# Prologue of the fused attention and gated-FFN kernel: constant loading and the Vector engine's start-up synchronisation

A Trainium2 kernel in raw Bass, reviewed for correctness before it was run.

## The reference

~~~python
import numpy as np
import jax
import jax.numpy as jnp
def _softmax(x, axis=-1):
    return jax.nn.softmax(x, axis=axis)
def _gelu(x):
    return jax.nn.gelu(x, approximate=True)
def _silu(x):
    return jax.nn.silu(x)
def _sigmoid(x):
    return jax.nn.sigmoid(x)
def _layernorm(x, axis=-1, eps=1e-05):
    m = jnp.mean(x, axis=axis, keepdims=True)
    v = jnp.var(x, axis=axis, keepdims=True)
    return (x - m) / jnp.sqrt(v + eps)
def _scatter_add(tgt, idx, src, axis=0):
    return tgt.at[idx].add(src)
def _segment_sum(src, seg, n):
    return jax.ops.segment_sum(src, seg, n)
kernel_name = 'mk_recurrent_d1_jaxref_r8_a4db24'
def setup_inputs(seed: int=0):
    np.random.seed(seed)
    _w = jnp.asarray
    def _L0_attn_setup():
        import jax, jax.numpy as jnp
        import numpy as np
        MAX_WAVELENGTH = 10000.0
        NEG_INF = -1000000000.0
        def apply_rope(x):
            S, D = (x.shape[1], x.shape[-1])
            inv_freq = 1.0 / MAX_WAVELENGTH ** (jnp.arange(0, D, 2, dtype=jnp.float32) / D)
            t = jnp.arange(S, dtype=jnp.float32)[:, None] * inv_freq[None, :]
            emb = jnp.concatenate([t, t], axis=-1)
            cos = jnp.cos(emb)[None, :, None, :].astype(x.dtype)
            sin = jnp.sin(emb)[None, :, None, :].astype(x.dtype)
            x1, x2 = jnp.split(x, 2, axis=-1)
            rotated = jnp.concatenate([-x2, x1], axis=-1)
            return x * cos + rotated * sin
        key = jax.random.key(seed)
        k1, k2, k3 = jax.random.split(key, 3)
        B, S, dim = (2, 256, 128)
        x = jax.random.normal(k1, (B, S, dim), dtype=jnp.float32)
        w_qkv = jax.random.normal(k2, (dim, 3 * dim), dtype=jnp.float32) * dim ** (-0.5)
        w_proj = jax.random.normal(k3, (dim, dim), dtype=jnp.float32) * dim ** (-0.5)
        b_proj = jnp.zeros((dim,), dtype=jnp.float32)
        return {'x': x, 'w_qkv': w_qkv, 'w_proj': w_proj, 'b_proj': b_proj}
    _L0_attn_in = _L0_attn_setup()
    def _L0_ffn_setup():
        import jax, jax.numpy as jnp
        import numpy as np
        DIM = 128
        HIDDEN = 384
        SCALE = 1.0 / 127.0
        def _dequant(w_int, dtype):
            return w_int.astype(dtype) * jnp.asarray(SCALE, dtype)
        key = jax.random.key(seed)
        k_x, k_g, k_u, k_d = jax.random.split(key, 4)
        x = jax.random.normal(k_x, (4, 256, DIM), dtype=jnp.float32)
        w_gate = jax.random.randint(k_g, (HIDDEN, DIM), -127, 128, dtype=jnp.int32)
        w_up = jax.random.randint(k_u, (HIDDEN, DIM), -127, 128, dtype=jnp.int32)
        w_down = jax.random.randint(k_d, (DIM, HIDDEN), -127, 128, dtype=jnp.int32)
        return {'x': x, 'w_gate': w_gate, 'w_up': w_up, 'w_down': w_down}
    _L0_ffn_in = _L0_ffn_setup()
    _d = {'L0_attn_x': _L0_attn_in['x'], 'L0_attn_w_qkv': _L0_attn_in['w_qkv'], 'L0_attn_w_proj': _L0_attn_in['w_proj'], 'L0_attn_b_proj': _L0_attn_in['b_proj'], 'L0_ffn_w_gate': _L0_ffn_in['w_gate'], 'L0_ffn_w_up': _L0_ffn_in['w_up'], 'L0_ffn_w_down': _L0_ffn_in['w_down']}
    _x0 = _d['L0_attn_x']
    _d['L0_attn_x'] = jax.random.normal(jax.random.fold_in(jax.random.key(seed), 1), (8, 512, 128), dtype=_x0.dtype)
    del _x0
    return _d
def reference(L0_attn_x, L0_attn_w_qkv, L0_attn_w_proj, L0_attn_b_proj, L0_ffn_w_gate, L0_ffn_w_up, L0_ffn_w_down):
    def _L0_attn_ref(x, w_qkv, w_proj, b_proj):
        import jax, jax.numpy as jnp
        import numpy as np
        MAX_WAVELENGTH = 10000.0
        NEG_INF = -1000000000.0
        def apply_rope(x):
            S, D = (x.shape[1], x.shape[-1])
            inv_freq = 1.0 / MAX_WAVELENGTH ** (jnp.arange(0, D, 2, dtype=jnp.float32) / D)
            t = jnp.arange(S, dtype=jnp.float32)[:, None] * inv_freq[None, :]
            emb = jnp.concatenate([t, t], axis=-1)
            cos = jnp.cos(emb)[None, :, None, :].astype(x.dtype)
            sin = jnp.sin(emb)[None, :, None, :].astype(x.dtype)
            x1, x2 = jnp.split(x, 2, axis=-1)
            rotated = jnp.concatenate([-x2, x1], axis=-1)
            return x * cos + rotated * sin
        B, S, dim = x.shape
        heads = 16
        head_dim = dim // heads
        scale = head_dim ** (-0.5)
        qkv = x @ w_qkv
        qkv = qkv.reshape(B, S, 3, heads, head_dim)
        Q, K, V = (qkv[:, :, 0], qkv[:, :, 1], qkv[:, :, 2])
        Q = apply_rope(Q)
        K = apply_rope(K)
        attn = jnp.einsum('bqhd,bkhd->bhqk', Q, K) * scale
        causal = jnp.tril(jnp.ones((S, S), dtype=bool))[None, None]
        attn = jnp.where(causal, attn, jnp.asarray(NEG_INF, attn.dtype))
        attn = jax.nn.softmax(attn, axis=-1)
        out = jnp.einsum('bhqk,bkhd->bqhd', attn, V).reshape(B, S, dim)
        return out @ w_proj + b_proj
    def _L0_ffn_ref(x, w_gate, w_up, w_down):
        import jax, jax.numpy as jnp
        import numpy as np
        DIM = 128
        HIDDEN = 384
        SCALE = 1.0 / 127.0
        def _dequant(w_int, dtype):
            return w_int.astype(dtype) * jnp.asarray(SCALE, dtype)
        wg = _dequant(w_gate, x.dtype)
        wu = _dequant(w_up, x.dtype)
        wd = _dequant(w_down, x.dtype)
        gate = jnp.einsum('bsd,hd->bsh', x, wg)
        up = jnp.einsum('bsd,hd->bsh', x, wu)
        h = jax.nn.silu(gate) * up
        return jnp.einsum('bsh,dh->bsd', h, wd)
    x = L0_attn_x
    xn = _layernorm(x, axis=-1)
    s = _L0_attn_ref(xn, L0_attn_w_qkv, L0_attn_w_proj, L0_attn_b_proj)
    g = _silu(_L0_ffn_ref(xn, L0_ffn_w_gate, L0_ffn_w_up, L0_ffn_w_down))
    x = x + s * g
    return x
_drawn_inputs = setup_inputs
def setup_inputs(seed=0):
    import zlib
    import numpy as np
    out = dict(_drawn_inputs(seed))
    spreads = {'L0_attn_b_proj': (0.0, 0.1)}
    factors = {}
    for name, (base, spread) in spreads.items():
        noise = np.random.default_rng([zlib.crc32(name.encode()), seed]).standard_normal(out[name].shape)
        drawn = base * np.exp(spread * noise) if base else spread * noise
        out[name] = jnp.asarray(drawn.astype(out[name].dtype))
    for name, factor in factors.items():
        out[name] = (out[name] * factor).astype(out[name].dtype)
    return out
~~~

## The kernel before

This version deadlocked:

~~~text
DeadlockException: Deadlock detected!
simulate(): machine quiescent with 19 timeline(s) still parked — deadlock:
  core 0 I-1167: parked on SemWait { wait: SyncWait { sync_type: semaphore, id: 115, ant_name: Some("tp_done"), wait_mode: sem_ge_imm, wait_value: Some(1), wait_reg: None }, receive_overhead_ns: 8 }
  core 0 I-1169: parked on DeviceAcquire { device: Engine { engine: Activation, component: WAIT_STAGE }, role: OTHER, parts: DeviceParts { mask: 65535, mode: 0 } }
  core 0 I-1171: parked on DeviceAcquire { device: Engine { engine: Activation, component: WAIT_STAGE }, role: OTHER, parts: DeviceParts { mask: 65535, mode: 0 } }
  core 0 I-1173: parked on DeviceAcquire { device: Engine { engine: Activation, component: WAIT_STAGE }, role: OTHER, parts: DeviceParts { mask: 65535, mode: 0 } }
  core 0 I-1175: parked on DeviceAcquire { device: Engine { engine: Activation, component: WAIT_STAGE }, role: OTHER, parts: DeviceParts { mask: 65535, mode: 0 } }
  core 0 I-1177: parked on DeviceAcquire { device: Engine { engine: Activation, component: WAIT_STAGE }, role: OTHER, parts: DeviceParts { mask: 65535, mode: 0 } }
  core 0 I-1179: parked on DeviceAcquire { device: Engine { engine: Activation, component: WAIT_STAGE }, role: OTHER, parts: DeviceParts { mask: 65535, mode: 0 } }
  core 0 I-1181: parked on DeviceAcquire { device: Engine { engine: Activation, component: WAIT_STAGE }, role: OTHER, parts: DeviceParts { mask: 65535, mode: 0 } }
[cut]
~~~

~~~python
import concourse.bass as bass
from concourse import mybir
from contextlib import ExitStack
B, S, D = 8, 512, 128
H, DH = 16, 8
HID = 384
P = 128
TB = S // P
NT = B * TB
HC = HID // P
GH = 4
NG = H // GH
GROUPS = B * NG
NPROD = 6
ROWS = NPROD * DH
SHIFT_ROW = ROWS
SHIFTS = 3
MASK_ROW = 64
HALF = P // 2
PAIRS = ("hml", "hm", "h")
TILES = 10
RING = 3
M_BANK, O_BANK, X_BANK = 3, 6, 7
EPS = 1e-5
MASKED = -1.0e9
def wait(eng, sem, value):
    if isinstance(value, int) and value <= 0:
        return
    eng.wait_ge(sem, value)
def wait_apart(eng, sem, value, met, met_value):
    if not isinstance(value, int):
        value = eng.to_reg(value)
    eng.wait_ge(met, met_value)
    wait(eng, sem, value)
def exists(b, g):
    return not isinstance(b, int) or 0 <= NG * b + g < GROUPS
def attn_ffn_block(nc, x, w_qkv, w_proj, b_proj, w_gate, w_up, w_down,
                   cos_t, sin_t, ident_f, ident_h, fixed_rows, zero_rows, scratch, out):
    fp32 = mybir.dt.float32
    bf16 = mybir.dt.bfloat16
    i32 = mybir.dt.int32
    ALU = mybir.AluOpType
    ACT = mybir.ActivationFunctionType
    AX = mybir.AxisListType
    SCALE = float(DH) ** -0.5
    x_v = x.rearrange("b (t p) d -> p (b t) d", p=P)
    out_v = out.rearrange("b (t p) d -> p (b t) d", p=P)
    ctx = ExitStack()
    with ctx:
        def sb(name, shape, dt=fp32):
            return ctx.enter_context(nc.sbuf_tensor(name, shape, dt))
        def sem(name):
            return ctx.enter_context(nc.semaphore(name))
        cosT, sinT = sb("cosT", [P, S]), sb("sinT", [P, S])
        idf, idh = sb("idf", [P, P]), sb("idh", [P, P], bf16)
        wqkv, wqk = sb("wqkv", [P, 3 * D]), sb("wqk", [P, 2, D])
        wp, bias = sb("wp", [P, D]), sb("bias", [P, D])
        wgT, wuT, wdT = sb("wgT", [P, HC, P]), sb("wuT", [P, HC, P]), sb("wdT", [P, HC, P])
        x_all = sb("x_all", [P, NT, D])
        gate_all = sb("gate_all", [P, NT, D])
        v_all = sb("v_all", [P, NT, D])
        stats, t6 = sb("stats", [P, NT, 6]), sb("t6", [P, 5, NT])
        mean, rstd = sb("mean", [P, NT]), sb("rstd", [P, NT])
        xnT = sb("xnT", [P, S])
        thf = sb("thf", [P, S])
        ropc, rops, roped, rest = (sb("ropc", [P, 2, S]), sb("rops", [P, 2, S]),
                                   sb("roped", [P, 2, S]), sb("rest", [P, 2, S]))
        parts = sb("parts", [P, 2, 2, 3, S], bf16)
        QA, QH, KA = (sb(name, [P, NG, GH, S], bf16) for name in ("QA", "QH", "KA"))
        PT = sb("PT", [P, 2, GH, 1280])
        Vb = sb("Vb", [P, TB, 2, GH, 2, 32])
        rmax, nmax = sb("rmax", [P, 2, GH, TB]), sb("nmax", [P, 3, GH * TB])
        msp, mT = sb("msp", [P, 8, GH * TB], bf16), sb("mT", [3 * GH * TB, 2, P], bf16)
        OS, rl, AN, AT = sb("OS", [P, S]), sb("rl", [P, TB, 8]), sb("AN", [P, TB, D]), sb("AT", [P, S])
        sS, fo = sb("sS", [P, TB, D]), sb("fo", [P, TB, D])
        pt_flat = PT[:, :, :, :].rearrange("p a h c -> p (a h c)")
        xn = pt_flat[:, 0:S].rearrange("p (t d) -> p t d", d=D)
        wi = pt_flat[:, S:S + 3 * HID].bitcast(i32).rearrange("p (w c k) -> p w c k", w=3, c=HC)
        wf = pt_flat[:, S + 3 * HID:S + 6 * HID].rearrange("p (w c k) -> p w c k", w=3, c=HC)
        fo1 = S + 6 * HID
        th, ups, t1, hT = (pt_flat[:, fo1 + i * HC * S:fo1 + (i + 1) * HC * S].rearrange("p (c s) -> p c s", c=HC)
                           for i in range(4))
        bank = [ctx.enter_context(nc.psum_tensor(f"bank{i}", [P, S], fp32)) for i in range(8)]
        idf_in, consts_in, wi_in, x_in = sem("idf_in"), sem("consts_in"), sem("wi_in"), [sem(f"x_in{i}") for i in range(4)]
        dve_prep, pool_prep = sem("dve_prep"), sem("pool_prep")
        var_ready, std_ready, xn_ready = sem("var_ready"), sem("std_ready"), sem("xn_ready")
        wf_ready, wT_done, wT_ready = sem("wf_ready"), sem("wT_done"), sem("wT_ready")
        tp_done, xnT_ready = sem("tp_done"), sem("xnT_ready")
        gate_done, up_done, th_ready, up_copied, t1_ready, h_ready = (
            sem("gate_done"), sem("up_done"), sem("th_ready"), sem("up_copied"), sem("t1_ready"), sem("h_ready"))
        down_done, thf_ready, g_stored = sem("down_done"), sem("thf_ready"), sem("g_stored")
        q_done, k_done, v_done, v_stored = sem("q_done"), sem("k_done"), sem("v_done"), sem("v_stored")
        q_roped, k_roped, roped_ready = sem("q_roped"), sem("k_roped"), sem("roped_ready")
        hi_ready, rest_ready, mid_ready, lo_ready = (
            sem("hi_ready"), sem("rest_ready"), sem("mid_ready"), sem("lo_ready"))
        parts_written, fixed_in, zeros_in = sem("parts_written"), sem("fixed_in"), sem("zeros_in")
        aug_in = [sem(f"aug_in{i}") for i in range(NG)]
        shift_in = [sem("shift_in0"), sem("shift_in1")]
        e_done, exp_done, m_done, red_done = sem("e_done"), sem("exp_done"), sem("m_done"), sem("red_done")
        masked, pv_done, o_copied, vb_ready = sem("masked"), sem("pv_done"), sem("o_copied"), sem("vb_ready")
        shift_chain, msp_ready, mt_done, mt_copied = (
            sem("shift_chain"), sem("msp_ready"), sem("mt_done"), sem("mt_copied"))
        tr_done, rl_ready, norm_ready, ant_done, at_copied = (
            sem("tr_done"), sem("rl_ready"), sem("norm_ready"), sem("ant_done"), sem("at_copied"))
        proj_done, s_ready, sg_ready, f_ready, out_written = (
            sem("proj_done"), sem("s_ready"), sem("sg_ready"), sem("f_ready"), sem("out_written"))
        block = ctx.enter_context(nc.Block())
        def at_parity(t, b):
            return t[:, b % 2] if isinstance(b, int) else t[:, bass.ds(b % 2, 1)].rearrange("p o q a s -> p (o q) a s")
        def exp_blocks(k):
            if k < 4:
                return [(0, k, 0)]
            if k < 8:
                return [(0, k - 4, 1), (384, k - 4, 3)]
            return [(0, 2 * (k - 8), 2), (256, 2 * (k - 8) + 1, 2)]
        def max_blocks(k):
            pair, r = divmod(k, 5)
            if r < 2:
                return [(0, 2 * pair + r, 3)]
            if r < 4:
                return [(0, 2 * pair + r - 2, 2), (384, 2 * pair + r - 2, 0)]
            return [(0, 2 * pair, 1), (256, 2 * pair + 1, 1)]
        def freed(b, g, k):
            tile = TILES * (g % NG) + k
            return b * (TILES * NG) + TILES * g + k + (0 if tile == 0 else 1 - RING)
        def ring(g, k):
            return (TILES * (g % NG) + k) % RING
        KEY_COL = {0: 0, 1: 512, 3: 896, 2: 1024}
        def attention_steps(eng, step, tail=lambda: None):
            step(-1, 2)
            tail()
            step(-1, 3)
            for g in range(2 * NG):
                step(g // NG, g % NG)
            with eng.Fori(2, B - 1) as b:
                for g in range(NG):
                    step(b, g)
            for g in range(NG):
                step(B - 1, g)
            for g in range(3):
                step(B, g)
        @block.sync
        def _(sp):
            def load_x(i):
                sp.dma_start(x_all[:, 8 * i:8 * i + 8, :], x_v[:, 8 * i:8 * i + 8, :]).then_inc(x_in[i], 16)
            sp.dma_start(wi[:, 0, :, :], w_gate.rearrange("(c p) k -> p c k", p=P)).then_inc(wi_in, 16)
            sp.dma_start(wi[:, 1, :, :], w_up.rearrange("(c p) k -> p c k", p=P)).then_inc(wi_in, 16)
            sp.dma_start(wi[:, 2, :, :], w_down.rearrange("p (c k) -> p c k", c=HC)).then_inc(wi_in, 16)
            for i in range(4):
                load_x(i)
            for i, dst in enumerate((QA, QH, KA)):
                sp.dma_start(dst[SHIFT_ROW:P, :, :, :].rearrange("p g h s -> p (g h) s"),
                             fixed_rows[i].rearrange("p (o s) -> p o s", o=1)
                             .broadcast_to([P - SHIFT_ROW, NG * GH, S])).then_inc(fixed_in, 16)
            sp.dma_start(scratch[:, 0, SHIFT_ROW:SHIFT_ROW + SHIFTS, :, :].rearrange("b r h s -> b r (h s)"),
                         zero_rows.rearrange("(o r) n -> o r n", o=1).broadcast_to([B, SHIFTS, H * S])).then_inc(zeros_in, 16)
            def write_parts(b):
                wait_apart(sp, parts_written, b * 96, wi_in, 48)
                wait_apart(sp, lo_ready, b + 1, wi_in, 48)
                row = 0
                for n, names in enumerate(PAIRS):
                    m = len(names)
                    dst_q = scratch[b, 0, row:row + m * DH].rearrange("(a d) h t -> (d h) a t", a=m)
                    dst_k = scratch[b, 1, row:row + m * DH].rearrange("(a d) h t -> (d h) a t", a=m)
                    sp.dma_start(dst_q, at_parity(parts, b)[:, 0, 0:m, :]).then_inc(parts_written, 16)
                    sp.dma_start(dst_k, at_parity(parts, b)[:, 1, n:n + 1, :].broadcast_to([P, m, S])).then_inc(parts_written, 16)
                    row += m * DH
            def load_aug(b, g):
                if not exists(b, g):
                    return
                bb, slot = b + g // NG, g % NG
                first = (slot // 2) * 8 + slot % 2
                wait_apart(sp, e_done, b * (TILES * NG) + TILES * (g - NG + 1), wi_in, 48)
                for side, dst, rows in ((0, QA, ROWS + SHIFTS), (1, KA, ROWS), (0, QH, ROWS)):
                    sp.dma_start(dst[0:rows, slot, :, :],
                                 scratch[bb, side, 0:rows, first:first + 7:2, :]).then_inc(aug_in[slot], 16)
            def step(b, g):
                if not isinstance(b, int) or b >= 0:
                    load_aug(b, g + 3)
                if exists(b, g + 1):
                    gn = g + 1
                    wait_apart(sp, mt_copied, b * NG + gn + 1, wi_in, 48)
                    wait_apart(sp, e_done, b * (TILES * NG) + TILES * (gn - NG + 1), wi_in, 48)
                    for part in range(3):
                        sp.dma_start(QA[SHIFT_ROW + part:SHIFT_ROW + part + 1, gn % NG, :, :]
                                     .rearrange("o h (i q) -> o (h i) q", q=P),
                                     mT[16 * part:16 * part + 16, gn % 2, :]).then_inc(shift_in[gn % 2], 16)
                if isinstance(b, int) and b == 0 and g == 0:
                    sp.wait_ge(parts_written, 96 * B)
                if g == 0 and (not isinstance(b, int) or b >= 2):
                    store(b - 2)
            def store(b):
                wait_apart(sp, f_ready, b + 1, wi_in, 48)
                sp.dma_start(out_v[:, bass.ds(b * TB, TB), :], fo[:, :, :]).then_inc(out_written, 16)
            write_parts(0)
            sp.wait_ge(parts_written, 96)
            sp.wait_ge(fixed_in, 48)
            sp.wait_ge(zeros_in, 16)
            for g in range(3):
                load_aug(0, g)
            with sp.Fori(1, B - 1) as b:
                write_parts(b)
            attention_steps(sp, step, lambda: write_parts(B - 1))
            store(B - 1)
            wait(sp, out_written, 16 * B)
        @block.gpsimd
        def _(pool):
            nc.gpsimd.memset(Vb[:, :, :, :, :, :], 0.0).then_inc(pool_prep, 1)
            pool.wait_ge(pool_prep, 1)
            nc.gpsimd.memset(msp[:, 3:8, :], 0.0).then_inc(pool_prep, 1)
            for gl in range(2):
                nc.gpsimd.memset(Vb[:, :, :, :, gl, 16 * gl + DH:16 * gl + 2 * DH], 1.0).then_inc(pool_prep, 1)
            def hidden(b):
                for c in range(HC):
                    wait(pool, t1_ready, b * HC + c + 1)
                    wait(pool, up_copied, b * HC + c + 1)
                    if c == 0:
                        wait(pool, down_done, b)
                    nc.gpsimd.tensor_tensor(hT[:, c, :], t1[:, c, :], ups[:, c, :], ALU.mult).then_inc(h_ready, 1)
            def low_parts(b):
                wait(pool, mid_ready, b + 1)
                nc.gpsimd.tensor_tensor(at_parity(parts, b)[:, :, 2, :], rest[:, :, :],
                                        at_parity(parts, b)[:, :, 1, :],
                                        ALU.subtract).then_inc(lo_ready, 1)
            hidden(0)
            hidden(1)
            low_parts(0)
            with pool.Fori(2, B) as b:
                hidden(b)
                low_parts(b - 1)
            def tail():
                low_parts(B - 1)
            def shift_parts(b, g):
                wait_apart(pool, mt_done, b * NG + g, pool_prep, 4)
                wait_apart(pool, red_done, b * (TILES * NG) + TILES * (g + 1), pool_prep, 4)
                flat = rmax[:, g % 2, :, :].rearrange("p h i -> p (h i)")
                for stage in range(5):
                    if stage == 0:
                        ins = nc.gpsimd.tensor_scalar(nmax[:, 0, :], flat, -1.0, None, ALU.mult)
                    elif stage == 1:
                        ins = nc.gpsimd.tensor_copy(msp[:, 0, :], nmax[:, 0, :])
                    elif stage == 2:
                        ins = nc.gpsimd.tensor_tensor(nmax[:, 1, :], nmax[:, 0, :], msp[:, 0, :], ALU.subtract)
                    elif stage == 3:
                        ins = nc.gpsimd.tensor_copy(msp[:, 1, :], nmax[:, 1, :])
                    else:
                        ins = nc.gpsimd.tensor_tensor(msp[:, 2, :], nmax[:, 1, :], msp[:, 1, :], ALU.subtract)
                    if stage < 4:
                        ins.then_inc(shift_chain, 1)
                        wait_apart(pool, shift_chain, b * (4 * NG) + 4 * g + stage + 1, pool_prep, 4)
                    else:
                        ins.then_inc(msp_ready, 1)
            def step(b, g):
                if g % 2 == 0 and exists(b, g):
                    half = g // 2
                    wait(pool, pv_done, b * (4 * NG) + 4 * (g - 2))
                    wait(pool, v_stored, B)
                    wait(pool, pool_prep, 4)
                    for gl in range(2):
                        src = v_all[:, bass.ds(b * TB, TB), :].rearrange(
                            "p t (f c a d) -> p t f c a d", f=2, c=GH, a=2)[:, :, half, :, gl, :]
                        nc.gpsimd.tensor_copy(Vb[:, :, half, :, gl, 16 * gl:16 * gl + DH], src).then_inc(vb_ready, 1)
                if exists(b, g):
                    par = g % 2
                    for j, after in ((0, 4), (1, 8), (3, 8), (2, 10)):
                        wait_apart(pool, exp_done, b * (TILES * NG) + TILES * g + after, pool_prep, 4)
                        blk = PT[:, par, :, KEY_COL[j]:KEY_COL[j] + P]
                        nc.gpsimd.affine_select(out=blk, in_=blk, compare_op=ALU.is_ge, fill=0.0, base=0,
                                                pattern=[[0, GH], [1, P]],
                                                channel_multiplier=-1).then_inc(masked, 1)
                if exists(b, g + 2):
                    shift_parts(b, g + 2)
                if g == 3 and (not isinstance(b, int) or 1 <= b < B):
                    finish(b - 1)
            def finish(b):
                wait(pool, s_ready, b + 1)
                pool.wait_ge(g_stored, B)
                wait(pool, out_written, b * 16)
                nc.gpsimd.tensor_tensor(sS[:, :, :], sS[:, :, :], gate_all[:, bass.ds(b * TB, TB), :],
                                        ALU.mult).then_inc(sg_ready, 1)
                wait(pool, sg_ready, b + 1)
                nc.gpsimd.tensor_tensor(fo[:, :, :], sS[:, :, :], x_all[:, bass.ds(b * TB, TB), :],
                                        ALU.add).then_inc(f_ready, 1)
            attention_steps(pool, step, tail)
            finish(B - 1)
        @block.scalar
        def _(act):
            act.dma_start(idf[:, :], ident_f).then_inc(idf_in, 16)
            for dst, src in ((wqkv[:, :], w_qkv), (wp[:, :], w_proj),
                             (bias[:, :], b_proj.rearrange("(o d) -> o d", o=1).broadcast_to([P, D])),
                             (cosT[:, :], cos_t), (sinT[:, :], sin_t), (idh[:, :], ident_h)):
                act.dma_start(dst, src).then_inc(consts_in, 16)
            act.wait_ge(var_ready, 1)
            first = rstd[:, 0:2 * TB]
            nc.scalar.activation(first, first, ACT.Sqrt).then_inc(std_ready, 1)
            for w, dst in enumerate((wgT, wuT, wdT)):
                act.wait_ge(wT_done, w + 1)
                nc.scalar.activation(dst[:, :, :].rearrange("p c k -> p (c k)"), bank[2 + w][:, 0:HID],
                                     ACT.Copy, scale=0.5 if w == 2 else 1.0).then_inc(wT_ready, 1)
            def normed(b):
                wait(act, tp_done, b + 1)
                wait(act, v_done, b)
                nc.scalar.activation(xnT[:, :], bank[0][:, :], ACT.Copy).then_inc(xnT_ready, 1)
            def outer_tanh(b):
                wait(act, down_done, b + 1)
                wait(act, g_stored, b)
                nc.scalar.activation(thf[:, :], bank[1][:, :], ACT.Tanh, scale=0.5).then_inc(thf_ready, 1)
            def chunk(b, c):
                wait(act, gate_done, b * HC + c + 1)
                wait(act, t1_ready, (b - 1) * HC + c + 1)
                nc.scalar.activation(th[:, c, :], bank[2 + 2 * c][:, :], ACT.Tanh, scale=0.5).then_inc(th_ready, 1)
                wait(act, up_done, b * HC + c + 1)
                wait(act, h_ready, (b - 1) * HC + c + 1)
                nc.scalar.activation(ups[:, c, :], bank[3 + 2 * c][:, :], ACT.Copy).then_inc(up_copied, 1)
            def high_parts(b):
                wait(act, roped_ready, b + 1)
                wait(act, parts_written, (b - 1) * 96)
                nc.scalar.activation(at_parity(parts, b)[:, :, 0, :], roped[:, :, :], ACT.Copy).then_inc(hi_ready, 1)
            def mid_parts(b):
                wait(act, rest_ready, b + 1)
                nc.scalar.activation(at_parity(parts, b)[:, :, 1, :], rest[:, :, :], ACT.Copy).then_inc(mid_ready, 1)
            def store_v(b):
                wait(act, v_done, b + 1)
                nc.scalar.activation(v_all[:, bass.ds(b * TB, TB), :].rearrange("p t d -> p (t d)"),
                                     bank[4][:, :], ACT.Copy).then_inc(v_stored, 1)
            def batch(b, first):
                normed(b)
                if first:
                    others = rstd[:, 2 * TB:NT]
                    act.wait_ge(var_ready, 2)
                    nc.scalar.activation(others, others, ACT.Sqrt).then_inc(std_ready, 1)
                else:
                    outer_tanh(b - 1)
                chunk(b, 0)
                if not first:
                    high_parts(b - 1)
                chunk(b, 1)
                if not first:
                    mid_parts(b - 1)
                chunk(b, 2)
                store_v(b)
            batch(0, True)
            batch(1, False)
            batch(2, False)
            with act.Fori(3, B) as b:
                batch(b, False)
            def tail():
                high_parts(B - 1)
                mid_parts(B - 1)
                outer_tanh(B - 1)
            def copy_shift(b, g):
                wait(act, mt_done, b * NG + g + 1)
                wait(act, shift_in[g % 2], b * 96 + 48 * ((g - 2) // 2 + 1))
                nc.scalar.activation(mT[:, g % 2, :], bank[X_BANK][0:3 * GH * TB, 0:P // 2].bitcast(bf16),
                                     ACT.Copy).then_inc(mt_copied, 1)
            def copy_o(b, half):
                wait(act, pv_done, b * (4 * NG) + 8 * half + 8)
                wait(act, tr_done, b * 2 + half)
                nc.scalar.activation(OS[:, :], bank[O_BANK][:, :], ACT.Copy).then_inc(o_copied, 1)
            def step(b, g):
                for k in range(TILES):
                    if exists(b, g):
                        n = b * (TILES * NG) + TILES * g + k
                        wait(act, e_done, n + 1)
                        if k == 0:
                            wait(act, pv_done, b * (4 * NG) + 4 * (g - 1))
                        src = bank[ring(g, k)][:, :]
                        if k < 4:
                            dst = PT[:, g % 2, k, 0:512]
                        elif k < 8:
                            dst = PT[:, g % 2, k - 4, 512:1024]
                        else:
                            dst = PT[:, g % 2, 2 * (k - 8):2 * (k - 8) + 2, 1024:1280]
                            src = src.rearrange("p (h q) -> p h q", h=2)
                        nc.scalar.activation(dst, src, ACT.Exp, scale=SCALE).then_inc(exp_done, 1)
                    if k == 4 and exists(b, g + 1):
                        copy_shift(b, g + 1)
                    if k == 7 and g == 2 and (not isinstance(b, int) or b >= 1):
                        wait(act, ant_done, b)
                        wait(act, proj_done, b - 1)
                        nc.scalar.activation(AT[:, :], bank[X_BANK][:, :], ACT.Copy).then_inc(at_copied, 1)
                if g == 0 and (not isinstance(b, int) or b >= 1):
                    copy_o(b - 1, 1)
                if g == 2 and exists(b, g) and (not isinstance(b, int) or b >= 0):
                    copy_o(b, 0)
            attention_steps(act, step, tail)
        @block.vector
        def _(dve):
            dve.wait_ge(wi_in, 48)
            for w in range(3):
                nc.vector.tensor_scalar(wf[:, w, :, :], wi[:, w, :, :], 1.0 / 127.0, None,
                                        ALU.mult).then_inc(wf_ready, 1)
            n = [0]
            def link(ins):
                n[0] += 1
                ins.then_inc(dve_prep, 1)
                dve.wait_ge(dve_prep, n[0])
            def statistics(first, last):
                for i in range(first // 2, last // 2):
                    dve.wait_ge(x_in[i], 16)
                    with dve.Fori(2 * i, 2 * i + 2) as b:
                        for u in range(TB):
                            nc.vector.bn_stats(stats[:, b * TB + u, :], x_all[:, b * TB + u, :]).then_inc(dve_prep, 1)
                n[0] += (last - first) * TB
                dve.wait_ge(dve_prep, n[0])
                r = slice(first * TB, last * TB)
                me, se, mo, so = (stats[:, r, i] for i in (1, 2, 4, 5))
                nc.vector.tensor_tensor(t6[:, 0, r], me, mo, ALU.add).then_inc(dve_prep, 1)
                nc.vector.tensor_tensor(t6[:, 1, r], me, mo, ALU.subtract).then_inc(dve_prep, 1)
                nc.vector.tensor_tensor(t6[:, 2, r], se, so, ALU.add).then_inc(dve_prep, 1)
                n[0] += 3
                dve.wait_ge(dve_prep, n[0])
                nc.vector.tensor_scalar(mean[:, r], t6[:, 0, r], 0.5, None, ALU.mult).then_inc(dve_prep, 1)
                nc.vector.tensor_tensor(t6[:, 3, r], t6[:, 1, r], t6[:, 1, r], ALU.mult).then_inc(dve_prep, 1)
                nc.vector.tensor_scalar(t6[:, 4, r], t6[:, 2, r], 1.0 / D, EPS, ALU.mult,
                                        ALU.add).then_inc(dve_prep, 1)
                n[0] += 3
                dve.wait_ge(dve_prep, n[0])
                nc.vector.scalar_tensor_tensor(out=rstd[:, r], in0=t6[:, 3, r], scalar=0.25, in1=t6[:, 4, r],
                                               op0=ALU.mult, op1=ALU.add).then_inc(var_ready, 1)
            def invert(first, last, count):
                dve.wait_ge(std_ready, count)
                link(nc.vector.reciprocal(rstd[:, first * TB:last * TB], rstd[:, first * TB:last * TB]))
            statistics(0, 2)
            dve.wait_ge(consts_in, 7 * 16)
            for i in range(2):
                nc.vector.tensor_copy(wqk[:, i, :].rearrange("p (d h) -> p d h", d=DH),
                                      wqkv[:, i * D:(i + 1) * D].rearrange("p (h d) -> p d h", d=DH)
                                      ).then_inc(wf_ready, 1)
            link(nc.vector.tensor_scalar(wp[:, :], wp[:, :], 0.5, None, ALU.mult))
            link(nc.vector.tensor_scalar(bias[:, :], bias[:, :], 0.5, None, ALU.mult))
            invert(0, 2, 1)
            def normalise_in(b):
                wait(dve, tp_done, b)
                for u in range(TB):
                    last = nc.vector.tensor_scalar(xn[:, u, :], x_all[:, b * TB + u, :],
                                                   mean[:, bass.ds(b * TB + u, 1)],
                                                   rstd[:, bass.ds(b * TB + u, 1)], ALU.subtract, ALU.mult)
                last.then_inc(xn_ready, 1)
            def outer_gate(b):
                wait(dve, thf_ready, b + 1)
                nc.vector.scalar_tensor_tensor(out=gate_all[:, bass.ds(b * TB, TB), :].rearrange("p t d -> p (t d)"),
                                               in0=thf[:, :], scalar=1.0, in1=bank[1][:, :],
                                               op0=ALU.add, op1=ALU.mult).then_inc(g_stored, 1)
            def gate(b, c):
                wait(dve, th_ready, b * HC + c + 1)
                wait(dve, h_ready, (b - 1) * HC + c + 1)
                nc.vector.scalar_tensor_tensor(out=t1[:, c, :], in0=th[:, c, :], scalar=1.0, in1=bank[2 + 2 * c][:, :],
                                               op0=ALU.add, op1=ALU.mult).then_inc(t1_ready, 1)
            def rest_of(b):
                wait(dve, hi_ready, b + 1)
                wait(dve, lo_ready, b)
                nc.vector.tensor_tensor(rest[:, :, :], roped[:, :, :], at_parity(parts, b)[:, :, 0, :],
                                        ALU.subtract).then_inc(rest_ready, 1)
            def rope(b):
                for i, (done, roped_sem) in enumerate(((q_done, q_roped), (k_done, k_roped))):
                    wait(dve, done, b + 1)
                    if i == 0:
                        wait(dve, roped_ready, b)
                    nc.vector.tensor_tensor(ropc[:, i, :], bank[2 + i][:, :], cosT[:, :],
                                            ALU.mult).then_inc(roped_sem, 1)
                    nc.vector.tensor_tensor(rops[0:64, i, :], bank[2 + i][64:128, :], sinT[64:128, :],
                                            ALU.mult).then_inc(roped_sem, 1)
                    nc.vector.tensor_tensor(rops[64:128, i, :], bank[2 + i][0:64, :], sinT[0:64, :],
                                            ALU.mult).then_inc(roped_sem, 1)
                wait(dve, q_roped, b * 3 + 3)
                wait(dve, k_roped, b * 3 + 3)
                wait(dve, rest_ready, b)
                nc.vector.tensor_tensor(roped[:, :, :], ropc[:, :, :], rops[:, :, :],
                                        ALU.add).then_inc(roped_ready, 1)
            def batch(b, first, last=False):
                if not first:
                    outer_gate(b - 1)
                if not last:
                    normalise_in(b + 1)
                gate(b, 0)
                if not first:
                    rest_of(b - 1)
                gate(b, 1)
                gate(b, 2)
                rope(b)
            normalise_in(0)
            statistics(2, B)
            invert(2, B, 2)
            batch(0, True)
            batch(1, False)
            with dve.Fori(2, B - 1) as b:
                batch(b, False)
            batch(B - 1, False, True)
            def tail():
                rest_of(B - 1)
                outer_gate(B - 1)
            def normalise(b, half):
                wait(dve, tr_done, b * 2 + half + 1)
                v = bank[X_BANK][:, :].rearrange("p (t e w) -> p t e w", t=TB, w=2 * DH)
                nc.vector.reciprocal(rl[:, :, :], v[:, :, :, DH]).then_inc(rl_ready, 1)
                wait(dve, rl_ready, b * 2 + half + 1)
                wait(dve, ant_done, b)
                nc.vector.tensor_tensor(AN[:, :, 64 * half:64 * half + 64].rearrange("p t (e d) -> p t e d", d=DH),
                                        v[:, :, :, 0:DH],
                                        rl[:, :, :].rearrange("p t (e o) -> p t e o", o=1).broadcast_to([P, TB, 8, DH]),
                                        ALU.mult).then_inc(norm_ready, 1)
            def projected(b):
                wait(dve, proj_done, b + 1)
                wait(dve, f_ready, b)
                nc.vector.tensor_tensor(sS[:, :, :], bank[X_BANK][:, :].rearrange("p (t d) -> p t d", t=TB),
                                        bias[:, :].rearrange("p (o d) -> p o d", o=1).broadcast_to([P, TB, D]),
                                        ALU.add).then_inc(s_ready, 1)
            def step(b, g):
                later = not isinstance(b, int)
                for k in range(TILES):
                    if exists(b, g + 2):
                        n = b * (TILES * NG) + TILES * (g + 2) + k
                        wait(dve, m_done, n + 1)
                        if k == 0:
                            wait(dve, msp_ready, b * NG + g + 1)
                        src = bank[M_BANK + ring(g + 2, k)]
                        blocks = max_blocks(k)
                        if blocks[0][2] == 1:
                            last = nc.vector.tensor_reduce(rmax[:, g % 2, blocks[0][1]:blocks[0][1] + 2, 1],
                                                           src[:, :].rearrange("p (h q) -> p h q", h=2), AX.X, ALU.max)
                        else:
                            for col, h, i in blocks:
                                last = nc.vector.tensor_reduce(rmax[:, g % 2, h, i:i + 1], src[:, col:col + P * (i + 1)],
                                                               AX.X, ALU.max)
                        last.then_inc(red_done, 1)
                    if k == 6 and g == 1 and (later or b >= 1):
                        normalise(b - 1, 1)
                    if k == 6 and g == 3 and exists(b, g):
                        normalise(b, 0)
                    if k == 9 and g == 2 and (later or b >= 1):
                        projected(b - 1)
            attention_steps(dve, step, tail)
        @block.tensor
        def _(pe):
            pe.wait_ge(idf_in, 16)
            pe.wait_ge(wf_ready, 3)
            for w in range(3):
                for c in range(HC):
                    last = nc.tensor.transpose(bank[2 + w][:, c * P:(c + 1) * P], wf[:, w, c, :], idf[:, :])
                last.then_inc(wT_done, 1)
            pe.wait_ge(wT_ready, 3)
            pe.wait_ge(consts_in, 6 * 16)
            pe.wait_ge(wf_ready, 5)
            def transpose_in(b):
                wait(pe, xn_ready, b + 1)
                wait(pe, xnT_ready, b)
                for u in range(TB):
                    last = nc.tensor.transpose(bank[0][:, u * P:(u + 1) * P], xn[:, u, :], idf[:, :])
                last.then_inc(tp_done, 1)
            def down(b):
                wait(pe, h_ready, (b + 1) * HC)
                wait(pe, g_stored, b)
                for u in range(TB):
                    for c in range(HC):
                        last = nc.tensor.matmul(bank[1][:, u * P:(u + 1) * P], hT[:, c, u * P:(u + 1) * P],
                                                wdT[:, c, :], start=(c == 0), stop=(c == HC - 1))
                last.then_inc(down_done, 1)
            def products(b):
                wait(pe, xnT_ready, b + 1)
                free_gate = ((q_roped, b * 3), (v_stored, b), (t1_ready, b * HC))
                free_up = ((k_roped, b * 3), (up_copied, (b - 1) * HC + 2), (up_copied, b * HC))
                for c in range(HC):
                    wait(pe, *free_gate[c])
                    nc.tensor.matmul(bank[2 + 2 * c][:, :], wgT[:, c, :], xnT[:, :], start=True,
                                     stop=True).then_inc(gate_done, 1)
                    wait(pe, *free_up[c])
                    nc.tensor.matmul(bank[3 + 2 * c][:, :], wuT[:, c, :], xnT[:, :], start=True,
                                     stop=True).then_inc(up_done, 1)
                wait(pe, t1_ready, b * HC + 1)
                nc.tensor.matmul(bank[2][:, :], wqk[:, 0, :], xnT[:, :], start=True, stop=True).then_inc(q_done, 1)
                wait(pe, up_copied, b * HC + 1)
                nc.tensor.matmul(bank[3][:, :], wqk[:, 1, :], xnT[:, :], start=True, stop=True).then_inc(k_done, 1)
                wait(pe, t1_ready, b * HC + 2)
                for u in range(TB):
                    last = nc.tensor.matmul(bank[4][:, u * P:(u + 1) * P], xnT[:, u * P:(u + 1) * P],
                                            wqkv[:, 2 * D:3 * D], start=True, stop=True)
                last.then_inc(v_done, 1)
            transpose_in(0)
            products(0)
            transpose_in(1)
            down(0)
            products(1)
            with pe.Fori(2, B) as b:
                transpose_in(b)
                down(b - 1)
                products(b)
            down(B - 1)
            def tail():
                pe.wait_ge(g_stored, B)
            def exp_tile(b, g, k):
                wait(pe, exp_done, freed(b, g, k))
                if k == 0:
                    wait(pe, shift_in[g % 2], b * 96 + 48 * (g // 2 + 1))
                for col, h, j in exp_blocks(k):
                    last = nc.tensor.matmul(bank[ring(g, k)][:, col:col + S - P * j],
                                            KA[0:MASK_ROW, g, h, P * j:P * (j + 1)], QA[0:MASK_ROW, g, h, P * j:S],
                                            start=True, stop=True)
                last.then_inc(e_done, 1)
            def max_tile(b, g, k):
                wait(pe, red_done, freed(b, g, k))
                slot = g % NG
                if k == 0:
                    wait(pe, aug_in[slot], (b + g // NG) * 48 + 48)
                for col, h, i in max_blocks(k):
                    dst, tokens = bank[M_BANK + ring(g, k)], slice(P * i, P * (i + 1))
                    if i > 0:
                        nc.tensor.matmul(dst[:, col:col + P * i], QA[0:MASK_ROW, slot, h, tokens],
                                         KA[0:MASK_ROW, slot, h, 0:P * i], start=True, stop=True)
                    for side, start in ((QA, P * i), (QH, P * i + HALF)):
                        last = nc.tensor.matmul(dst[:, col + start:col + start + HALF], side[:, slot, h, tokens],
                                                KA[:, slot, h, start:start + HALF], start=True, stop=True)
                last.then_inc(m_done, 1)
            def values(b, g, piece):
                j = (0, 1, 3, 2)[piece]
                gg = g % NG
                half, gl = gg // 2, gg % 2
                wait(pe, masked, b * (4 * NG) + 4 * g + piece + 1)
                if piece == 0 and gl == 0:
                    halves = b * 2 + g // 2
                    wait(pe, vb_ready, halves * 2 + 2)
                    wait(pe, o_copied, halves)
                for c in range(GH):
                    last = nc.tensor.matmul(bank[O_BANK][32 * c:32 * c + 32, P * j:S], Vb[:, j, half, c, gl, :],
                                            PT[:, gg % 2, c, KEY_COL[j]:KEY_COL[j] + S - P * j],
                                            start=(gl == 0 and piece == 0), stop=(gl == 1 and piece == 3))
                last.then_inc(pv_done, 1)
            def transpose_shift(b, g):
                wait(pe, msp_ready, b * NG + g + 1)
                before = {1: (norm_ready, b * 2 - 1), 2: (mt_copied, b * NG + g), 3: (norm_ready, b * 2),
                          4: (s_ready, b)}[g]
                wait(pe, *before)
                nc.tensor.transpose(bank[X_BANK][:, 0:P // 2].bitcast(bf16),
                                    msp[:, :, :].rearrange("p a m -> p (a m)"), idh[:, :]).then_inc(mt_done, 1)
            def transpose_sums(b, half):
                wait(pe, o_copied, b * 2 + half + 1)
                if exists(b, NG):
                    wait(pe, mt_copied, b * NG + 2 * half + 5)
                elif half == 0:
                    wait(pe, s_ready, b)
                else:
                    wait(pe, norm_ready, b * 2 + 1)
                for u in range(TB):
                    last = nc.tensor.transpose(bank[X_BANK][:, u * P:(u + 1) * P], OS[:, u * P:(u + 1) * P], idf[:, :])
                last.then_inc(tr_done, 1)
            def transpose_back(b):
                wait(pe, norm_ready, b * 2 + 2)
                if exists(b, NG):
                    wait(pe, mt_copied, b * NG + 8)
                for u in range(TB):
                    last = nc.tensor.transpose(bank[X_BANK][:, u * P:(u + 1) * P], AN[:, u, :], idf[:, :])
                last.then_inc(ant_done, 1)
            def project(b):
                wait(pe, at_copied, b + 1)
                for u in range(TB):
                    last = nc.tensor.matmul(bank[X_BANK][:, u * P:(u + 1) * P], AT[:, u * P:(u + 1) * P], wp[:, :],
                                            start=True, stop=True)
                last.then_inc(proj_done, 1)
            def step(b, g):
                later = not isinstance(b, int)
                for k in range(TILES):
                    if exists(b, g):
                        exp_tile(b, g, k)
                    if exists(b, g + 2):
                        max_tile(b, g + 2, k)
                    if k in (1, 3, 4, 7) and exists(b, g - 1):
                        values(b, g - 1, (1, 3, 4, 7).index(k))
                    if k == 3 and exists(b, g + 1):
                        transpose_shift(b, g + 1)
                    if k == 6 and g == 1 and (later or b >= 1):
                        transpose_sums(b - 1, 1)
                    if k == 6 and g == 3 and exists(b, g):
                        transpose_sums(b, 0)
                    if k == 6 and g == 2 and (later or b >= 1):
                        transpose_back(b - 1)
                    if k == 9 and g == 2 and (later or b >= 1):
                        project(b - 1)
            pe.wait_ge(k_roped, 3 * B)
            pe.wait_ge(q_roped, 3 * B)
            pe.wait_ge(v_stored, B)
            pe.wait_ge(t1_ready, HC * B)
            pe.wait_ge(up_copied, HC * B)
            pe.wait_ge(pool_prep, 4)
            attention_steps(pe, step, tail)
def kernel(L0_attn_x, L0_attn_w_qkv, L0_attn_w_proj, L0_attn_b_proj, L0_ffn_w_gate, L0_ffn_w_up, L0_ffn_w_down):
    import numpy as np
    import ml_dtypes
    import concourse.bacc as bacc
    from concourse.bass_utils import run_bass_kernel_spmd as run
    freq = (1.0 / np.float32(10000.0) ** (np.arange(0, DH, 2, dtype=np.float32) / np.float32(DH))).astype(np.float32)
    angle = np.arange(S, dtype=np.float32)[None, :] * np.repeat(np.tile(freq, 2), H)[:, None]
    cos = np.cos(angle).astype(np.float32)
    sin = np.sin(angle).astype(np.float32)
    sin[P // 2:] *= np.float32(-1.0)
    t, pos = np.arange(HALF)[:, None], np.arange(S)[None, :] % P
    fixed = np.zeros((3, P - SHIFT_ROW, S), np.float32)
    at = MASK_ROW - SHIFT_ROW
    fixed[0, at:] = pos < t
    fixed[1, at:] = np.where(pos < HALF, t == 0, pos - HALF < t)
    fixed[2, at:] = np.where(pos % HALF >= t, MASKED, 0.0)
    fixed[2, :SHIFTS] = 1.0
    consts = {
        "cos_t": cos, "sin_t": sin,
        "ident_f": np.eye(P, dtype=np.float32), "ident_h": np.eye(P, dtype=np.float32).astype(ml_dtypes.bfloat16),
        "fixed_rows": fixed.astype(ml_dtypes.bfloat16),
        "zero_rows": np.zeros((SHIFTS, H * S), ml_dtypes.bfloat16),
    }
    arrays = {"x": L0_attn_x, "w_qkv": L0_attn_w_qkv, "w_proj": L0_attn_w_proj, "b_proj": L0_attn_b_proj,
              "w_gate": L0_ffn_w_gate, "w_up": L0_ffn_w_up, "w_down": L0_ffn_w_down, **consts}
    arrays = {f"in_{k}": np.ascontiguousarray(a) for k, a in arrays.items()}
    nc = bacc.Bacc("TRN2", target_bir_lowering=False, num_devices=1)
    args = [nc.dram_tensor(k, a.shape, mybir.dt.from_np(a.dtype), kind="ExternalInput").ap()
            for k, a in arrays.items()]
    scratch = nc.dram_tensor("scratch", (B, 2, ROWS + SHIFTS, H, S), mybir.dt.bfloat16, kind="Internal").ap()
    out = nc.dram_tensor("out_y", (B, S, D), mybir.dt.float32, kind="ExternalOutput").ap()
    attn_ffn_block(nc, *args, scratch, out)
    r = run(nc, [arrays], core_ids=[0])
    return r.results[0]["out_y"]
~~~

## The change

The kernel computes layernorm, 16-head causal attention with RoPE, and a gated FFN for eight batches in hand-synchronised Bass. The identity matrix is loaded on its own semaphore, `idf_in`, so that TensorE can start the weight transposes early, while the other constants share `consts_in`. The edit brings the Vector engine's wait on `consts_in` into line with the loads that now feed that semaphore. The first two batches' statistics can then be finished, and the first batch normalised, before the rest of the input is reduced.

~~~diff
--- before.py
+++ after.py
@@ -421,9 +421,9 @@
             def invert(first, last, count):
                 dve.wait_ge(std_ready, count)
                 link(nc.vector.reciprocal(rstd[:, first * TB:last * TB], rstd[:, first * TB:last * TB]))
             statistics(0, 2)
-            dve.wait_ge(consts_in, 7 * 16)
+            dve.wait_ge(consts_in, 6 * 16)
             for i in range(2):
                 nc.vector.tensor_copy(wqk[:, i, :].rearrange("p (d h) -> p d h", d=DH),
                                       wqkv[:, i * D:(i + 1) * D].rearrange("p (h d) -> p d h", d=DH)
                                       ).then_inc(wf_ready, 1)
~~~

## The check

The check is the build for the chip, then a run in the instruction-level simulator with its race detector on. The run must end, and the outputs must be finite and agree with the reference within bounds. The ways it can end:

A. it passes
B. a data race: two accesses to the same memory (SBUF, PSUM or DRAM) that nothing orders, a PSUM bank conflict among them
C. a semaphore race: a wait that different increments can meet, or an increment or clear that is not ordered with a wait and can change what the wait sees
D. deadlock or hang: instructions wait on each other for ever, whether the build finds the cycle, the simulator stops, or the run times out
E. NaN or inf turns up in an output or on the way
F. wrong values: finite, but they differ from the reference by more than the check allows
G. a read of memory that was never written or still holds another tile's data, or an access out of bounds
H. the build refuses the kernel: no space, an operand or instruction that the hardware rules do not allow, or a check of the builder such as low-precision accumulation
I. the chip stops the program with an error

## The review, before the run

**The edited wait.** The Activation queue issues `idf` with `.then_inc(idf_in, 16)`. It then loops over `wqkv`, `wp`, `bias`, `cosT`, `sinT` and `idh`, each with `.then_inc(consts_in, 16)`. That is six loads, so `consts_in` ends at 96.
- The old wait of 112 could never be met. VectorE stopped, `wf_ready` stayed at 3, PE waited for 5, and ACT parked on `tp_done` ≥ 1, as reported.
- 96 is the full count, so no partial set of loads can satisfy it. PE uses the same `6 * 16`.
- VectorE never reads `idf`. PE does, behind `pe.wait_ge(idf_in, 16)`.

**Prologue beyond that wait, which the earlier run never reached.**
- `dve_prep`: `statistics(0, 2)` adds 8+3+3=14, two `link`s make 16 and `invert(0, 2, 1)` makes 17. `statistics(2, B)` adds 24+3+3 to reach 47, and `invert(2, B, 2)` makes 48. Every wait uses the running `n[0]`.
- `var_ready`/`std_ready`: ACT takes `var_ready` 1, gives `std_ready` 1, copies the weights, and runs `normed(0)`. It then takes `var_ready` 2 and gives `std_ready` 2.
- VectorE issues `normalise_in(0)` before `statistics(2, B)`. So `tp_done` 1 does not depend on the second half, and there is no cycle.
- The halves of `rstd`, `mean` and `t6` are disjoint: columns 0–7 and 8–31. `normalise_in(2)` comes after the second `invert`.
- Variance is `(se+so)/128 + 0.25*(me-mo)^2`, which is right for 64 even and 64 odd elements.

**Batch loop.**
- Banks 2–4 are free after `wT_ready` 3. Later reuse is guarded by `free_gate` and `free_up`.
- `xnT` is guarded by `v_done`, `xn` by `tp_done`, `hT` by `down_done`, `rest` by `lo_ready`, and `parts` by `parts_written`. Each `write_parts` adds exactly 96 after waiting for `b * 96`.
- The overlays in `PT` end at column 8960 of 10240.

**Handover to attention.** PE waits for all of `q_roped`, `k_roped`, `v_stored`, `t1_ready` and `up_copied`, and for `g_stored` in `tail`. This frees banks 0–7 before reuse.
- The tail chain is not circular. `write_parts(7)` needs `low_parts(7)`, which follows `shift_parts` for group 0. That needs only `red_done` 10, fed by slot 0, which SP loaded earlier.

**Rings.** Tile n waits for n−2 completions. Where the index restarts, tile 39 and tile 40 both use ring slot 0, and `freed` then requires all n.

**X_BANK, the least trusted place.** Per batch the order is shift 1, shift 2, sums half 1, shift 3, transpose back, project, shift 4, sums half 0.
- `transpose_sums(b-1, 1)` waits for `mt_copied` 4b+3, which `copy_shift(b, 2)` supplies at k=4 of the same step.
- `transpose_back(b-1)` waits for 4b+4, and `transpose_shift(b, 4)` waits for `s_ready` b.
- The last batch takes the `norm_ready` and `s_ready` branches, which are reachable.

**DMA counts.** `aug_in` and `shift_in` rise by 48 per group. A slot's next load follows `e_done` of its last user. `copy_shift` at g=1 waits for `b * 96`, the right count for group g−2. Stores and `finish` alternate through `f_ready` and `out_written`.

**Values and initialisation.**
- The six products of the three-way bf16 split fill 48 rows. Shift rows start at zero from `zero_rows`, and rows 51–63 are zero.
- The max pass writes and reduces all 16 `rmax` entries. Row-max shifting keeps causal exponents at or below about 0. Non-causal elements of diagonal blocks stay modest and are cleared by `affine_select`.
- O_BANK starts once per half with j=0 over all 512 columns, so later pieces accumulate onto set bits, each head in its own 32-partition quadrant. This fits the PSUM page of the Trainium skill, which states that a start clears bits per bank and quadrant.
- The 0.5 factors in `wp`, `bias` and `wdT` match the two tanh-form SiLUs.

**Build.** Only an integer wait value changes, and the previous version already built and ran in the simulator.

The remaining doubt is that the earlier run stopped before most of this code executed. No cycle or unordered pair turned up in the trace.

Chances: A 86%, B 4%, C 2%, D 3%, E 1%, F 2%, G 1%, H 0.5%, I 0.5%.

Forecast: A

## The result

The version passed the check.

## Why

**The edited wait decides the outcome.** The deadlocked version and this one differ in one line. VectorE waited for `consts_in` at `7 * 16` = 112 and now waits at `6 * 16` = 96.

- Only the ACT loop over `wqkv`, `wp`, `bias`, `cosT`, `sinT` and `idh` feeds that semaphore: six loads of 16, so 96 in all. `idf` counts on `idf_in`.
- In VectorE's code order the wait stands before the two `wqk` copies that raise `wf_ready` from 3 to 5.
- On PE, `pe.wait_ge(wf_ready, 5)` stands before `transpose_in(0)`, whose last transpose raises `tp_done`.
- On ACT, `normed(0)` waits for `tp_done` 1. The printed dump shows a wait on `tp_done` for 1 and later instructions held at the Activation engine's wait stage. VectorE's and PE's own waits are not among the printed lines, so their places follow from the code.

The opposite slip, `5 * 16`, could let the wait pass before every constant had landed, because different mixes of completions can make 80. Reads of `wqkv`, `wp` or `bias` could then run ahead of their loads. Not run.

**Prologue counts.** `dve_prep` is waited at 8, 11, 14, 15, 16, 17 and so on, each equal to all the increments issued so far. `statistics(0, 2)` covers eight tiles, which is what `x_in[0]` brings in. Had `n[0]` missed one of the grouped additions, a wait would pass early and a statistic could be read before it was written.

**`QA` read twice with different shift rows.** `max_tile` needs rows 48–50 at zero, and `exp_tile` needs them at minus the row maximum.
- The shift DMA waits for `mt_copied`. That follows `msp_ready`, which follows `red_done` at 10 per group, so every max tile of the group is done.
- `exp_tile` then waits for `shift_in`.
- A shift written earlier would enter the maximum itself.

**Score rings.** `freed` gives n−2 completions for tile n with `RING = 3`, so within a batch the previous user n−3 has been drained. Forty tiles per batch are not a multiple of three: tiles 39 and 40 both use slot 0, and the branch `0 if tile == 0` asks for all 40. Without it tile 40 would wait for only 38, and its matmul could overwrite tile 39.

**`X_BANK`.** From batch 1 on, each user waits for the consumer of the user before it (the last batch's `transpose_sums` and `transpose_back` take other branches):
- shift 1 on `norm_ready` 2b−1;
- shift 2 on `mt_copied` 4b+2;
- `transpose_sums(b - 1, 1)` on 4b+3;
- shift 3 on `norm_ready` 2b;
- `transpose_back(b - 1)` on 4b+4;
- `project` on `at_copied`;
- shift 4 on `s_ready` b;
- `transpose_sums(b, 0)` on 4b+5.

Where no other wait on PE's path already covers that reader, a wait one lower could let PE write the bank while ACT or VectorE still reads it.

**`O_BANK`.** `start=(gl == 0 and piece == 0)` opens each half once, with j=0 over all 512 columns. Each pair of heads, `gl` 0 and 1, shares its own 32 partitions. A start at `gl == 1` as well would discard the first head's sums in each quadrant and leave its denominator zero, which the reciprocal turns into inf.

**`PT`.** The prologue overlays end at column 8960 of 10240. Their last reader, `down`, is covered by `g_stored` B in PE's `tail`, ahead of the first `exp_tile`.

**Not settled.** The pass shows that outputs met the bounds. It gives no error margin, and no variant with one of these guards removed was run.

## On a chip

Nothing shown was run on a chip. The ScalarE page of the Trainium skill gives `Exp` and `Sqrt` table errors well above fp32 rounding, and nothing shown says how closely the simulator follows them, so the accuracy of `ACT.Exp` and `ACT.Sqrt` there is open. Timing is open too, although the PSUM and SBUF hand-overs traced in the code rest on semaphores and each engine's program order, not on speed.

## The review in hindsight

The forecast was right. The deciding step was counting producers: "That is six loads, so `consts_in` ends at 96", followed by the chain from `wf_ready` to `tp_done` that explains the printed deadlock.

The review then did the work the old run could not do, since that run stopped in the prologue. It carried the counts through `dve_prep`, the ring restart at tiles 39 and 40, and the order of users of `X_BANK`, and named the last as the least trusted place.

One link was left thin. It says shift rows "start at zero from `zero_rows`", but does not say what keeps the later shift DMA away from `max_tile`'s reads of the same `QA` rows. The chain `red_done`, `msp_ready`, `mt_done`, `mt_copied` does so, and it was there to quote. The words "each head in its own 32-partition quadrant" are also wrong: two heads, `gl` 0 and 1, share each quadrant, which is why the second must not start.

## What to carry to other kernels

When loads are split between semaphores, count the increments each one can ever receive and compare every wait on every engine with that total. A wait above the total never ends. A wait below the total of several DMAs in flight does not say which of them has landed, as the Trainium skill's page on DMA bandwidth and descriptors explains. When a one-number change frees an early deadlock, trace everything behind it, because the failed run tested none of that code.
